# Build the horizontally shifted image copies on chip: load each pair once, reflect its edges on the Vector engine, and shift by SBUF-to-SBUF DMA

A Trainium2 kernel in raw Bass, reviewed for correctness before it was run.

## The reference

~~~python
import numpy as np
import jax
import jax.numpy as jnp
def _softmax(x, axis=-1):
    return jax.nn.softmax(x, axis=axis)
def _gelu(x):
    return jax.nn.gelu(x, approximate=True)
def _silu(x):
    return jax.nn.silu(x)
def _sigmoid(x):
    return jax.nn.sigmoid(x)
def _layernorm(x, axis=-1, eps=1e-5):
    m = jnp.mean(x, axis=axis, keepdims=True)
    v = jnp.var(x, axis=axis, keepdims=True)
    return (x - m) / jnp.sqrt(v + eps)
def _scatter_add(tgt, idx, src, axis=0):
    return tgt.at[idx].add(src)
def _segment_sum(src, seg, n):
    return jax.ops.segment_sum(src, seg, n)
kernel_name = 'mk_conv_preact_d2_conv_nchw64_704276'
def setup_inputs(seed: int = 0):
    np.random.seed(seed)
    _w = jnp.asarray
    def _rec_inputs():
        import jax
        import jax.numpy as jnp
        _gk = jax.random.key(seed)
        x = -7.109e-05 + 0.9999 * jax.random.normal(jax.random.fold_in(_gk, 1), (16, 64, 256, 256), jnp.float32)
        return x
    x = _rec_inputs()
    def _L0_conv_setup():
        import jax, jax.numpy as jnp
        import numpy as np
        B, C, H, W, K = (16, 64, 256, 256, 7)
        PAD = K // 2
        HID = C // 4
        key = jax.random.key(seed)
        k_x, k_w1, k_w2 = jax.random.split(key, 3)
        x = jax.random.normal(k_x, (B, C, H, W), dtype=jnp.float32)
        w1 = jax.random.normal(k_w1, (C, HID), dtype=jnp.float32) * (1.0 / np.sqrt(C))
        b1 = jnp.zeros((HID,), dtype=jnp.float32)
        w2 = jax.random.normal(k_w2, (HID, C * K * K), dtype=jnp.float32) * (1.0 / np.sqrt(HID))
        b2 = jnp.zeros((C * K * K,), dtype=jnp.float32)
        return {'x': x, 'w1': w1, 'b1': b1, 'w2': w2, 'b2': b2}
    _L0_conv_all = _L0_conv_setup()
    _L0_conv_in = {k: v for k, v in _L0_conv_all.items() if k in ('w1', 'b1', 'w2', 'b2', )}
    del _L0_conv_all
    def _L1_conv_setup():
        import jax, jax.numpy as jnp
        import numpy as np
        BLOCK = 8
        BIT = 8
        def _dct_mat(n=BLOCK):
            i = np.arange(n)
            k = np.arange(n)[:, None]
            D = np.cos(np.pi * (2 * i + 1) * k / (2 * n))
            s = np.full((n, 1), np.sqrt(2.0 / n))
            s[0, 0] = np.sqrt(1.0 / n)
            return jnp.asarray((D * s).astype(np.float32))
        key = jax.random.key(seed)
        k1, _ = jax.random.split(key)
        N, C, H, W = (16, 64, 256, 256)
        x = jax.random.normal(k1, (N, C, H, W), dtype=jnp.float32)
        q_table = jnp.ones((8, 8), dtype=jnp.float32)
        return {'x': x, 'q_table': q_table, 'is_encoder': 1}
    _L1_conv_all = _L1_conv_setup()
    _L1_conv_in = {k: v for k, v in _L1_conv_all.items() if k in ('q_table', )}
    del _L1_conv_all
    return {
        "x": x,
        "L0_conv_w1": _L0_conv_in["w1"],
        "L0_conv_b1": _L0_conv_in["b1"],
        "L0_conv_w2": _L0_conv_in["w2"],
        "L0_conv_b2": _L0_conv_in["b2"],
        "L1_conv_q_table": _L1_conv_in["q_table"],
    }
def reference(x, L0_conv_w1, L0_conv_b1, L0_conv_w2, L0_conv_b2, L1_conv_q_table):
    import jax
    import jax.numpy as jnp
    def _L0_conv_ref(x, w1, b1, w2, b2):
        import jax, jax.numpy as jnp
        import numpy as np
        B, C, H, W, K = (16, 64, 256, 256, 7)
        PAD = K // 2
        HID = C // 4
        b, c, h, w = x.shape
        pooled = jnp.mean(x, axis=(2, 3))
        hdn = jax.nn.gelu(pooled @ w1 + b1, approximate=False)
        weights = jax.nn.sigmoid(hdn @ w2 + b2).reshape(b * c, 1, K, K)
        xp = jnp.pad(x, ((0, 0), (0, 0), (PAD, PAD), (PAD, PAD)), mode='reflect')
        xp = xp.reshape(1, b * c, h + 2 * PAD, w + 2 * PAD)
        out = jax.lax.conv_general_dilated(xp, weights, window_strides=(1, 1), padding='VALID', dimension_numbers=('NCHW', 'OIHW', 'NCHW'), feature_group_count=b * c)
        return out.reshape(b, c, h, w)
    def _L1_conv_ref(x, q_table, is_encoder):
        import jax, jax.numpy as jnp
        import numpy as np
        BLOCK = 8
        BIT = 8
        def _dct_mat(n=BLOCK):
            i = np.arange(n)
            k = np.arange(n)[:, None]
            D = np.cos(np.pi * (2 * i + 1) * k / (2 * n))
            s = np.full((n, 1), np.sqrt(2.0 / n))
            s[0, 0] = np.sqrt(1.0 / n)
            return jnp.asarray((D * s).astype(np.float32))
        N, C, H, W = x.shape
        Hb, Wb = (H // BLOCK, W // BLOCK)
        D = _dct_mat()
        xb = x.reshape(N, C, Hb, BLOCK, Wb, BLOCK)
        q = q_table[:, None, :]
        if is_encoder:
            X = jnp.einsum('ij,ncpjqk,lk->ncpiql', D, xb, D)
            X = jnp.round(X / q)
            X = jnp.clip(X, -2 ** (BIT - 1), 2 ** (BIT - 1) - 1)
            return X.reshape(N, C, H, W)
        else:
            X = xb * q
            out = jnp.einsum('ji,ncpjqk,kl->ncpiql', D, X, D)
            return out.reshape(N, C, H, W)
    def _gn(v, G=32, eps=1e-5):
        B_, C_, H_, W_ = v.shape
        g = v.reshape(B_, G, C_ // G, H_, W_)
        m = jnp.mean(g, axis=(2, 3, 4), keepdims=True)
        s = jnp.var(g, axis=(2, 3, 4), keepdims=True)
        return ((g - m) / jnp.sqrt(s + eps)).reshape(v.shape)
    def _ln_c(v, eps=1e-6):
        m = jnp.mean(v, axis=1, keepdims=True)
        s = jnp.var(v, axis=1, keepdims=True)
        return (v - m) / jnp.sqrt(s + eps)
    def _ln_t(v, eps=1e-5):
        m = jnp.mean(v, axis=-1, keepdims=True)
        s = jnp.var(v, axis=-1, keepdims=True)
        return (v - m) / jnp.sqrt(s + eps)
    def _to_tokens(v):
        B_, C_, H_, W_ = v.shape
        return v.reshape(B_, C_, H_ * W_).transpose(0, 2, 1)
    def _from_tokens(t, like):
        B_, C_, H_, W_ = like.shape
        return t.transpose(0, 2, 1).reshape(B_, C_, H_, W_)
    x = x + _L0_conv_ref(_gn(x), L0_conv_w1, L0_conv_b1, L0_conv_w2, L0_conv_b2)
    x = x + _L1_conv_ref(_gn(x), L1_conv_q_table, 1)
    return x
_drawn_inputs = setup_inputs
def setup_inputs(seed=0):
    import zlib
    import numpy as np
    out = dict(_drawn_inputs(seed))
    spreads = {'L0_conv_b1': (0.0, 0.1), 'L0_conv_b2': (0.0, 0.1), 'L1_conv_q_table': (1.0, 0.2)}
    factors = {'L0_conv_w1': 33.651}
    for name, (base, spread) in spreads.items():
        noise = np.random.default_rng([zlib.crc32(name.encode()), seed]).standard_normal(out[name].shape)
        drawn = base * np.exp(spread * noise) if base else spread * noise
        out[name] = jnp.asarray(drawn.astype(out[name].dtype))
    for name, factor in factors.items():
        out[name] = (out[name] * factor).astype(out[name].dtype)
    return out
~~~

## The kernel before

This version passed the check below.

~~~python
from contextlib import ExitStack
import numpy as np
import concourse.bass as bass
from concourse import mybir
F32 = mybir.dt.float32
I8 = mybir.dt.int8
I32 = mybir.dt.int32
ALU = mybir.AluOpType
ACT = mybir.ActivationFunctionType
B, C, H, W = 16, 64, 256, 256
TAPS, PAD, HID = 7, 3, 16
NQ = TAPS * TAPS
EPS = 1e-5
P = 128
NCH = B * C
PAIRS = NCH // 2
BLK = 32
NBLK = H // BLK
PB = 2 * NBLK
SH = 3
HALO0 = SH * BLK
KP = HALO0 + SH * 2 * PAD
STEPS = -(-TAPS // SH)
WP = W + 2 * PAD
SLOTS = BLK + 2 * PAD
JOBS = C // 2
JS = 4
SLICES = -(-STEPS * SLOTS // JS)
NSLOT = SLICES * JS
HW = H * W
NH = 2
IMG = NH * W
DEEP = 4
GROUPS = PAIRS // DEEP
BG = JOBS // DEEP
MLP_STEPS = 8
LEAD = 2 * JOBS + MLP_STEPS
def constants():
    sel = np.zeros((NSLOT, NQ, KP), np.float32)
    def partition(shift, row):
        if row < 0:
            return HALO0 + 2 * PAD * shift + row + PAD
        if row >= BLK:
            return HALO0 + 2 * PAD * shift + PAD + row - BLK
        return BLK * shift + row
    for t in range(STEPS):
        for slot in range(SLOTS):
            edge = "top" if slot < PAD else "bottom" if slot >= PAD + BLK else ""
            m = slot if edge == "top" else slot - 2 * PAD if edge else slot - PAD
            for dy in range(TAPS):
                row = m + dy - PAD
                if edge == "top" and row < 0:
                    row = -row
                if edge == "bottom" and row >= BLK:
                    row = 2 * (BLK - 1) - row
                for s in range(SH):
                    dx = SH * t + s
                    if dx < TAPS:
                        sel[t * SLOTS + slot, dy * TAPS + dx, partition(s, row)] += 1
    sel = sel.reshape(SLICES, JS, NQ, KP).transpose(0, 2, 1, 3).reshape(SLICES, NQ, JS * KP)
    i, k = np.arange(8), np.arange(8)[:, None]
    d = np.cos(np.pi * (2 * i + 1) * k / 16) * np.where(k == 0, np.sqrt(1 / 8), np.sqrt(2 / 8))
    dct = np.kron(np.eye(P // 8), d.astype(np.float32).T).astype(np.float32)
    mask = np.zeros((P, SH, PB * PAD), np.int32)
    for p in range(KP):
        mask[p, p // BLK if p < HALO0 else (p - HALO0) // (2 * PAD)] = 1
    cols = np.zeros((P, 4 + HID), np.float32)
    cols[:, 0] = np.where(np.arange(P) % 8 == 0, -8.0, 0.0)
    cols[NQ // 2, 1] = 1.0
    cols[:HID, 4:] = np.eye(HID)
    return {"c_sel": np.ascontiguousarray(sel), "c_dct": dct, "c_mask": mask.reshape(P, -1), "c_cols": cols}
def build(nc, x, w1, b1, w2, b2, q_table, c_sel, c_dct, c_mask, c_cols, out):
    x_rows = x.rearrange("b c h w -> (b c h) w")
    out_rows = out.rearrange("b c h w -> (b c h) w")
    PR = 2 * H
    with ExitStack() as ctx:
        def sb(name, shape, dt=F32):
            return ctx.enter_context(nc.sbuf_tensor(name, shape, dt))
        def psum(name, shape):
            return ctx.enter_context(nc.psum_tensor(name, shape, F32))
        def sem(name):
            return ctx.enter_context(nc.semaphore(name))
        xb = [sb(f"xb{i}", [P, PB * WP]) for i in range(DEEP)]
        xb3 = [t[:, :].rearrange("p (j w) -> p j w", w=WP) for t in xb]
        bt = sb("bt", [P, 2 * C * NSLOT])
        bands = bt[:, :].rearrange("p (c s) -> p c s", s=NSLOT)
        stage = [sb(f"stage{i}", [P, 2, STEPS, 3, BLK]) for i in range(2)]
        sel = [sb(f"sel{i}", [NQ, JS * KP]) for i in range(2)]
        wjob = [sb(f"wjob{i}", [NQ, C]) for i in range(2)]
        v = [sb(f"v{i}", [P, 2, IMG]) for i in range(DEEP)]
        y = [sb(f"y{i}", [P, 2, IMG]) for i in range(2)]
        xq = [sb(f"xq{i}", [P, 2, IMG], I8) for i in range(2)]
        o = [sb(f"o{i}", [P, 2, IMG]) for i in range(2)]
        invq = sb("invq", [P, IMG])
        q8 = sb("q8", [P, 8])
        dct = sb("dct", [P, P])
        mask = sb("mask", [P, SH * PB * PAD], I32)
        cols = sb("cols", [P, 4 + HID])
        kern = sb("kern", [NQ, 2 * C])
        c0 = sb("c0", [P, 4 * C])
        ones = sb("ones", [P, P])
        avg = sb("avg", [P, P])
        neg1 = sb("neg1", [NQ, P])
        xs = [sb(f"xs{i}", [P, 2 * IMG]) for i in range(DEEP)]
        st = sb("st", [P, C, 6])
        mp, dm, m2, mch, gmean, rstd, pooled = (sb(n, [P, C]) for n in
                                                ("mp", "dm", "m2", "mch", "gmean", "rstd", "pooled"))
        gsum, gvar, gstd = (sb(n, [P, C // 2]) for n in ("gsum", "gvar", "gstd"))
        w1b = sb("w1b", [NQ, C, HID])
        b1b = sb("b1b", [NQ, HID])
        w2q = sb("w2q", [NQ, C, HID])
        b2s = sb("b2s", [NQ, C])
        prod = sb("prod", [NQ, C * HID])
        pre, hidden = (sb(n, [NQ, HID]) for n in ("pre", "hidden"))
        logits, sig, kmean = (sb(n, [NQ, C]) for n in ("logits", "sig", "kmean"))
        bst = [sb(f"bst{i}", [P, 2, 6]) for i in range(2)]
        mom = [sb(f"mom{i}", [P, 2]) for i in range(2)]
        gmom = [sb(f"gmom{i}", [P, 2]) for i in range(2)]
        nvar = [sb(f"nvar{i}", [P, 1]) for i in range(2)]
        var1 = [sb(f"var1{i}", [P, 1]) for i in range(2)]
        std1 = [sb(f"std1{i}", [P, 1]) for i in range(2)]
        r0 = [sb(f"r0{i}", [P, 1]) for i in range(2)]
        nt = [sb(f"nt{i}", [P, 1]) for i in range(2)]
        rstd1 = [sb(f"rstd1{i}", [P, 1]) for i in range(2)]
        dcb = [sb(f"dcb{i}", [P, 1]) for i in range(2)]
        w2s = bt[0:HID, 0:C * NQ]
        ps_conv = psum("ps_conv", [P, 2, IMG])
        ps_a = psum("ps_a", [P, 2, IMG])
        ps_b = psum("ps_b", [P, 2, IMG])
        ps_band = psum("ps_band", [P, IMG])
        ps_small = psum("ps_small", [P, IMG])
        consts_in = sem("consts_in")
        params_in = sem("params_in")
        consts_set = sem("consts_set")
        stat_in = [sem(f"stat_in{i}") for i in range(DEEP)]
        stat_read = sem("stat_read")
        w2q_product = sem("w2q_product")
        w2q_ready = sem("w2q_ready")
        invq_chain = sem("invq_chain")
        invq_ready = sem("invq_ready")
        mean_chain = sem("mean_chain")
        row_means_ready = sem("row_means_ready")
        means_product = sem("means_product")
        dev_chain = sem("dev_chain")
        deviations_ready = sem("deviations_ready")
        deviations_product = sem("deviations_product")
        var_chain = sem("var_chain")
        gvar_ready = sem("gvar_ready")
        gstd_ready = sem("gstd_ready")
        hidden_chain = sem("hidden_chain")
        pre_ready = sem("pre_ready")
        hidden_ready = sem("hidden_ready")
        logit_chain = sem("logit_chain")
        logits_ready = sem("logits_ready")
        sig_ready = sem("sig_ready")
        kernel_chain = sem("kernel_chain")
        kmean_ready = sem("kmean_ready")
        c0_product = sem("c0_product")
        c0_ready = sem("c0_ready")
        xb_zeroed = sem("xb_zeroed")
        kernels_ready = sem("kernels_ready")
        pair_in = [sem(f"pair_in{i}") for i in range(DEEP)]
        sel_in = [sem(f"sel_in{i}") for i in range(2)]
        wjob_ready = sem("wjob_ready")
        band_product = sem("band_product")
        band_stored = sem("band_stored")
        staged = sem("staged")
        waited_dve = sem("waited_dve")
        waited_pool = sem("waited_pool")
        padded = sem("padded")
        pad_step = sem("pad_step")
        conv_done = sem("conv_done")
        v_ready = sem("v_ready")
        a_done = sem("a_done")
        y_ready = sem("y_ready")
        b_done = sem("b_done")
        dc_done = sem("dc_done")
        xq_ready = sem("xq_ready")
        o_ready = sem("o_ready")
        out_sent = [sem(f"out_sent{i}") for i in range(2)]
        bst_done = sem("bst_done")
        aggr_done = sem("aggr_done")
        mom_ready = sem("mom_ready")
        gmom_product = sem("gmom_product")
        gmom_read = sem("gmom_read")
        nvar_done = sem("nvar_done")
        var1_ready = sem("var1_ready")
        std1_ready = sem("std1_ready")
        r0_done = sem("r0_done")
        nt1_done = sem("nt1_done")
        nt2_done = sem("nt2_done")
        rstd1_done = sem("rstd1_done")
        def pair_n(i):
            return i + DEEP + 1
        def chan_n(i, ch):
            return 2 * (i + DEEP) + ch + 1
        def job_n(k):
            return k + 3
        block = ctx.enter_context(nc.Block())
        @block.sync
        def _(sp):
            sp.dma_start(dct[:, :], c_dct).then_inc(consts_in, 16)
            sp.dma_start(mask[:, :], c_mask).then_inc(consts_in, 16)
            sp.dma_start(cols[:, :], c_cols).then_inc(consts_in, 16)
            for g in range(P // 8):
                sp.dma_start(q8[8 * g:8 * g + 8, :], q_table).then_inc(consts_in, 16)
            sp.dma_start(w2s, w2).then_inc(params_in, 16)
            sp.dma_start(w1b[:, :, :], w1.rearrange("(o c) h -> o c h", o=1).broadcast_to([NQ, C, HID]))\
              .then_inc(params_in, 16)
            sp.dma_start(b1b[:, :], b1.rearrange("(o h) -> o h", o=1).broadcast_to([NQ, HID])).then_inc(params_in, 16)
            with nc.allow_non_contiguous_dma(reason="a table of 3136 numbers, once"):
                sp.dma_start(b2s[:, :], b2.rearrange("(c q) -> q c", q=NQ)).then_inc(params_in, 16)
            def load_stat(j, buf):
                sp.wait_ge(stat_read, pair_n(j - DEEP))
                sp.dma_start(xs[buf][:, :].rearrange("p (u w) -> p u w", w=W),
                             x_rows[bass.ds(j * PR, PR), :].rearrange("(u p) w -> p u w", p=P))\
                  .then_inc(stat_in[buf], 16)
            def load_sel(k, par):
                sp.wait_ge(band_product, job_n(k - 2))
                sp.dma_start(sel[par][:, :], c_sel[bass.ds(k % JOBS % SLICES, 1), :, :].rearrange("o q n -> (o q) n"))\
                  .then_inc(sel_in[par], 16)
            def load_pair(i, buf):
                sp.wait_ge(conv_done, chan_n(i - DEEP, 1))
                for s in range(SH):
                    to = slice(PAD - s, PAD - s + W)
                    src = x_rows[bass.ds(i * PR, PR), :].rearrange("(j r) w -> r j w", r=BLK)
                    sp.dma_start(xb3[buf][BLK * s:BLK * (s + 1), :, to], src).then_inc(pair_in[buf], 16)
                    h0 = HALO0 + 2 * PAD * s
                    src = x_rows[bass.ds(i * PR + BLK - PAD, PR - BLK), :].rearrange("(j r) w -> r j w", r=BLK)
                    sp.dma_start(xb3[buf][h0:h0 + PAD, 1:PB, to], src[0:PAD, :, :]).then_inc(pair_in[buf], 16)
                    src = x_rows[bass.ds(i * PR + BLK, PR - BLK), :].rearrange("(j r) w -> r j w", r=BLK)
                    sp.dma_start(xb3[buf][h0 + PAD:h0 + 2 * PAD, 0:PB - 1, to], src[0:PAD, :, :])\
                      .then_inc(pair_in[buf], 16)
            def store_pair(i, par):
                sp.wait_ge(o_ready, pair_n(i))
                sp.dma_start(out_rows[bass.ds(i * PR, PR), :].rearrange("(u p) w -> p u w", p=P),
                             o[par][:, :, :].rearrange("p c (u w) -> p (c u) w", w=W)).then_inc(out_sent[par], 16)
            def step(i, buf, stat=True, behind=True, pair=True, slices=True):
                if stat:
                    load_stat(i + LEAD + DEEP - 1, (buf - 1) % DEEP)
                if behind:
                    store_pair(i - 2, buf % 2)
                if pair:
                    load_pair(i + DEEP, buf)
                if slices:
                    load_sel(i + 2 + JOBS, buf % 2)
            with sp.Fori(0, LEAD // DEEP) as n:
                for k in range(DEEP):
                    load_stat(DEEP * n + k, k)
            for k in range(DEEP - 1):
                load_stat(LEAD + k, k)
            sp.wait_ge(xb_zeroed, DEEP)
            for k in range(DEEP):
                load_pair(k, k)
            for k in range(2):
                load_sel(JOBS + k, k)
            stat_end, sel_end = PAIRS - LEAD - DEEP + 1, PAIRS - JOBS - 2
            for k in range(DEEP):
                step(k, k, behind=(k >= 2))
            with sp.Fori(1, stat_end // DEEP) as n:
                for k in range(DEEP):
                    step(DEEP * n + k, k)
            for k in range(DEEP):
                i = stat_end // DEEP * DEEP + k
                step(i, k, stat=(i < stat_end))
            with sp.Fori(stat_end // DEEP + 1, sel_end // DEEP) as n:
                for k in range(DEEP):
                    step(DEEP * n + k, k, stat=False)
            for k in range(DEEP):
                i = sel_end // DEEP * DEEP + k
                step(i, k, stat=False, slices=(i < sel_end))
            with sp.Fori(sel_end // DEEP + 1, GROUPS - 1) as n:
                for k in range(DEEP):
                    step(DEEP * n + k, k, stat=False, slices=False)
            for i in range(PAIRS - DEEP, PAIRS + 2):
                store_pair(i - 2, i % 2)
            for par in range(2):
                sp.wait_ge(out_sent[par], 16 * (PAIRS // 2 + 1))
        @block.gpsimd
        def _(pool):
            nc.gpsimd.memset(ones[:, :], 1.0).then_inc(consts_set, 1)
            nc.gpsimd.memset(avg[:, :], 1.0 / P).then_inc(consts_set, 1)
            nc.gpsimd.memset(neg1[:, :], -1.0).then_inc(consts_set, 1)
            pool.sem_inc(wjob_ready, 2)
            pool.sem_inc(staged, DEEP)
            pool.sem_inc(out_sent[0], 16)
            pool.sem_inc(out_sent[1], 16)
            for t in xb:
                nc.gpsimd.memset(t[:, :], 0.0).then_inc(xb_zeroed, 1)
            def copy_kernels(k, par):
                pool.wait_ge(kernels_ready, k // JOBS + 1)
                pool.wait_ge(band_product, job_n(k - 2))
                pool.sem_inc(waited_pool, 1)
                nc.gpsimd.tensor_copy(wjob[par][:, :], kern[:, bass.ds(k // JOBS % 2 * C, C)]).then_inc(wjob_ready, 1)
            def stage_bands(i, par):
                pool.wait_ge(conv_done, chan_n(i - 2, 1))
                pool.wait_ge(band_stored, (i // JOBS) * JOBS + (JOBS + 2))
                pool.sem_inc(waited_pool, 1)
                src = bands[0:KP, bass.ds((2 * i) % (2 * C), 2), 0:STEPS * SLOTS]\
                    .rearrange("p c (t s) -> p c t s", s=SLOTS)
                to = stage[par]
                for ch in range(2):
                    nc.gpsimd.tensor_copy(to[0:KP, ch, :, 0, 0:PAD], src[:, ch, :, 0:PAD])
                    nc.gpsimd.tensor_copy(to[0:KP, ch, :, 0, PAD:BLK], src[:, ch, :, 2 * PAD:PAD + BLK])
                    nc.gpsimd.tensor_copy(to[0:KP, ch, :, 1, :], src[:, ch, :, PAD:PAD + BLK])
                    nc.gpsimd.tensor_copy(to[0:KP, ch, :, 2, 0:BLK - PAD], src[:, ch, :, PAD:BLK])
                    last = nc.gpsimd.tensor_copy(to[0:KP, ch, :, 2, BLK - PAD:BLK], src[:, ch, :, PAD + BLK:SLOTS])
                last.then_inc(staged, 1)
            with pool.Fori(0, JOBS // 2) as n:
                for par in range(2):
                    copy_kernels(2 * n + par, par)
            with pool.Fori(0, (PAIRS - JOBS) // 2) as n:
                for par in range(2):
                    copy_kernels(2 * n + (par + JOBS), par)
                    stage_bands(2 * n + par, par)
            with pool.Fori((PAIRS - JOBS) // 2, PAIRS // 2) as n:
                for par in range(2):
                    stage_bands(2 * n + par, par)
        @block.tensor
        def _(pe):
            pe.sem_inc(conv_done, 2 * DEEP)
            pe.sem_inc(a_done, 2 * DEEP)
            pe.sem_inc(b_done, 2 * DEEP)
            pe.sem_inc(band_product, 2)
            pe.sem_inc(gmom_product, DEEP)
            pe.wait_ge(consts_set, 3)
            def mlp(b, part):
                if part == 1:
                    pe.wait_ge(row_means_ready, b + 1)
                    pe.matmul(ps_small[:, C:2 * C], avg[:, :], mp[:, :], start=True, stop=True)\
                      .then_inc(means_product, 1)
                if part == 2:
                    pe.wait_ge(deviations_ready, b + 1)
                    pe.matmul(ps_small[:, 2 * C:3 * C], ones[:, :], m2[:, :], start=True, stop=True)\
                      .then_inc(deviations_product, 1)
                if part == 6:
                    pe.wait_ge(kmean_ready, b + 1)
                    pe.matmul(ps_small[:, 3 * C:4 * C], neg1[:, :], kmean[:, :], start=True, stop=True)\
                      .then_inc(c0_product, 1)
            def band_job(k, par):
                pe.wait_ge(sel_in[par], (k // 2) * 16 + 16)
                pe.wait_ge(wjob_ready, job_n(k))
                pe.wait_ge(band_stored, job_n(k - 1))
                for s in range(JS):
                    last = pe.matmul(ps_band[0:KP, s * C:(s + 1) * C], sel[par][:, s * KP:(s + 1) * KP],
                                     wjob[par][:, :], start=True, stop=True)
                last.then_inc(band_product, 1)
            def conv(i, buf, ch):
                pe.wait_ge(v_ready, chan_n(i - 1, ch))
                order = [(1, (0, 1), 1), (2, (0, 1), 1), (0, (0,), 0), (3, (0,), 1), (0, (1,), 1), (3, (1,), 2)]
                for t in range(STEPS):
                    for c, us, kind in order:
                        j = ch * NBLK + c + 4 * us[0]
                        rhs = xb3[buf][0:KP, j:j + 4 * (len(us) - 1) + 1:4, SH * t:SH * t + W]
                        to = ps_conv[BLK * c:BLK * (c + 1), ch, us[0] * W:(us[-1] + 1) * W]
                        last = pe.matmul(to, stage[buf % 2][0:KP, ch, t, kind, :], rhs,
                                         start=(t == 0 and us[0] == 0), stop=(t == STEPS - 1),
                                         skip_group_check=True)
                last.then_inc(conv_done, 1)
            def dct_a(i, buf, ch):
                pe.wait_ge(v_ready, chan_n(i, ch))
                pe.wait_ge(y_ready, chan_n(i - 1, ch))
                for u in range(NH):
                    for wh in range(2):
                        src = v[buf][:, ch, u * W + wh * P:u * W + (wh + 1) * P]
                        to = ps_a[:, ch, (wh * NH + u) * P:(wh * NH + u + 1) * P]
                        last = pe.matmul(to, src, dct[:, :], start=True, stop=True)
                last.then_inc(a_done, 1)
            def dct_b(i, par, ch):
                pe.wait_ge(y_ready, chan_n(i, ch))
                pe.wait_ge(xq_ready, chan_n(i - 1, ch))
                for u in range(NH):
                    for wh in range(2):
                        src = y[par][:, ch, (wh * NH + u) * P:(wh * NH + u + 1) * P]
                        to = ps_b[:, ch, u * W + wh * P:u * W + (wh + 1) * P]
                        last = pe.matmul(to, src, dct[:, :], start=True, stop=True)
                last.then_inc(b_done, 1)
            def group_moments(i, par, kernels=None):
                pe.wait_ge(mom_ready, i + 1)
                pe.wait_ge(gmom_read, pair_n(i - 1))
                if kernels:
                    mlp(*kernels)
                pe.matmul(ps_small[:, 0:2], avg[:, :], mom[par][:, :], start=True, stop=True)\
                  .then_inc(gmom_product, 1)
            def step(i, buf, behind=True, jobs=True, kernels=None):
                pe.wait_ge(padded, i + 1)
                pe.wait_ge(staged, pair_n(i))
                conv(i, buf, 0)
                if behind:
                    group_moments(i - 1, 1 - buf % 2, kernels)
                if jobs:
                    band_job(i + JOBS, buf % 2)
                conv(i, buf, 1)
                if behind:
                    dct_pair(i - 1, (buf - 1) % DEEP)
            def dct_pair(i, buf):
                for ch in range(2):
                    dct_a(i, buf, ch)
                for ch in range(2):
                    dct_b(i, buf % 2, ch)
            pe.wait_ge(consts_in, 16 * (3 + P // 8))
            pe.wait_ge(params_in, 64)
            for c in range(C):
                last = pe.matmul(ps_conv[0:NQ, c // 32, (c % 32) * HID:(c % 32 + 1) * HID],
                                 w2s[:, c * NQ:(c + 1) * NQ], cols[0:HID, 4:4 + HID], start=True, stop=True)
            last.then_inc(w2q_product, 1)
            for part in range(MLP_STEPS):
                mlp(0, part)
            pe.wait_ge(w2q_ready, 1)
            with pe.Fori(0, JOBS // 2) as n:
                for par in range(2):
                    band_job(2 * n + par, par)
            for part in range(MLP_STEPS):
                mlp(1, part)
            def mlp_steps(b):
                for s in range(MLP_STEPS):
                    step(JOBS * b + (JOBS - MLP_STEPS + s), s % DEEP, kernels=(b + 2, s))
            for i in range(DEEP):
                step(i, i, i > 0)
            with pe.Fori(1, BG - MLP_STEPS // DEEP) as g:
                for k in range(DEEP):
                    step(DEEP * g + k, k)
            mlp_steps(0)
            with pe.Fori(1, B - 2) as b:
                with pe.Fori(0, BG - MLP_STEPS // DEEP) as g:
                    for k in range(DEEP):
                        step(JOBS * b + DEEP * g + k, k)
                mlp_steps(b)
            with pe.Fori((B - 2) * BG, (B - 1) * BG) as g:
                for k in range(DEEP):
                    step(DEEP * g + k, k)
            with pe.Fori((B - 1) * BG, GROUPS) as g:
                for k in range(DEEP):
                    step(DEEP * g + k, k, jobs=False)
            group_moments(PAIRS - 1, 1)
            dct_pair(PAIRS - 1, DEEP - 1)
        @block.scalar
        def _(act):
            act.sem_inc(v_ready, 2 * DEEP)
            act.sem_inc(y_ready, 2 * DEEP)
            act.sem_inc(band_stored, 2)
            def mlp(b, part):
                if part == 2:
                    act.wait_ge(gvar_ready, b + 1)
                    nc.scalar.activation(gstd[:, :], gvar[:, :], ACT.Sqrt).then_inc(gstd_ready, 1)
                if part == 3:
                    act.wait_ge(pre_ready, b + 1)
                    nc.scalar.activation(hidden[:, :], pre[:, :], ACT.Gelu).then_inc(hidden_ready, 1)
                if part == 4:
                    act.wait_ge(logits_ready, b + 1)
                    nc.scalar.activation(sig[:, :], logits[:, :], ACT.Sigmoid).then_inc(sig_ready, 1)
            def load_sel(k, par):
                act.wait_ge(band_product, job_n(k - 2))
                act.dma_start(sel[par][:, :], c_sel[bass.ds(k % JOBS % SLICES, 1), :, :].rearrange("o q n -> (o q) n"))\
                   .then_inc(sel_in[par], 16)
            def store_bands(k, guard):
                act.wait_ge(band_product, job_n(k))
                if guard is not None:
                    act.wait_ge(staged, pair_n(guard))
                to = bands[0:KP, bass.ds(((k // JOBS) % 2) * C, C), bass.ds(k % JOBS % SLICES * JS, JS)]
                nc.scalar.activation(to, ps_band[0:KP, 0:JS * C].rearrange("p (s c) -> p c s", c=C), ACT.Identity)\
                  .then_inc(band_stored, 1)
            def read_conv(i, buf, ch):
                act.wait_ge(conv_done, chan_n(i, ch))
                if ch == 0:
                    act.wait_ge(c0_ready, i // JOBS + 1)
                act.wait_ge(o_ready, pair_n(i - DEEP))
                nc.scalar.activation(v[buf][:, ch, :], ps_conv[:, ch, :], ACT.Identity,
                                     bias=c0[:, bass.ds((2 * i + ch) % (4 * C), 1)]).then_inc(v_ready, 1)
            def read_a(i, par, ch):
                act.wait_ge(a_done, chan_n(i, ch))
                act.wait_ge(b_done, chan_n(i - 2, ch))
                nc.scalar.activation(y[par][:, ch, :], ps_a[:, ch, :], ACT.Identity).then_inc(y_ready, 1)
            def sqrt(i, par):
                act.wait_ge(var1_ready, i + 1)
                nc.scalar.activation(std1[par][:, :], var1[par][:, :], ACT.Sqrt).then_inc(std1_ready, 1)
            def step(i, buf, behind=True, jobs=True, kernels=None):
                read_conv(i, buf, 0)
                if jobs:
                    store_bands(i + JOBS, i)
                read_conv(i, buf, 1)
                if behind:
                    sqrt(i - 1, 1 - buf % 2)
                    for ch in range(2):
                        read_a(i - 1, 1 - buf % 2, ch)
                if kernels:
                    mlp(*kernels)
            for k in range(2):
                load_sel(k, k)
            act.wait_ge(w2q_product, 1)
            nc.scalar.activation(w2q[:, :, :].rearrange("q c h -> q (c h)"),
                                 ps_conv[0:NQ, :, :].rearrange("q k n -> q (k n)"), ACT.Identity)\
              .then_inc(w2q_ready, 1)
            for part in range(MLP_STEPS):
                mlp(0, part)
            with act.Fori(0, JOBS // 2 - 1) as n:
                for par in range(2):
                    store_bands(2 * n + par, None)
                    load_sel(2 * n + (par + 2), par)
            for par in range(2):
                store_bands(JOBS - 2 + par, None)
            for part in range(MLP_STEPS):
                mlp(1, part)
            def mlp_steps(b):
                for s in range(MLP_STEPS):
                    step(JOBS * b + (JOBS - MLP_STEPS + s), s % DEEP, kernels=(b + 2, s))
            for i in range(DEEP):
                step(i, i, i > 0)
            with act.Fori(1, BG - MLP_STEPS // DEEP) as g:
                for k in range(DEEP):
                    step(DEEP * g + k, k)
            mlp_steps(0)
            with act.Fori(1, B - 2) as b:
                with act.Fori(0, BG - MLP_STEPS // DEEP) as g:
                    for k in range(DEEP):
                        step(JOBS * b + DEEP * g + k, k)
                mlp_steps(b)
            with act.Fori((B - 2) * BG, (B - 1) * BG) as g:
                for k in range(DEEP):
                    step(DEEP * g + k, k)
            with act.Fori((B - 1) * BG, GROUPS) as g:
                for k in range(DEEP):
                    step(DEEP * g + k, k, jobs=False)
            sqrt(PAIRS - 1, 1)
            for ch in range(2):
                read_a(PAIRS - 1, 1, ch)
        @block.vector
        def _(dve):
            dve.sem_inc(xq_ready, 2 * DEEP)
            dve.sem_inc(o_ready, DEEP)
            dve.sem_inc(gmom_read, DEEP)
            dve.sem_inc(stat_read, DEEP)
            v_ = nc.vector
            pairs = lambda t: t[:, :].rearrange("p (g k) -> p g k", k=2)
            def chain(done, b, steps):
                def link(ins):
                    made.append(ins)
                    assert len(made) <= steps
                    ins.then_inc(done, 1)
                    dve.wait_ge(done, steps * b + len(made))
                made = []
                return link
            def stats(j, buf):
                dve.wait_ge(stat_in[buf], j // DEEP * 16 + 16)
                for ch in range(2):
                    last = v_.bn_stats(st[:, bass.ds(j % JOBS * 2 + ch, 1), :].rearrange("p o s -> p (o s)"),
                                       xs[buf][:, ch * IMG:(ch + 1) * IMG])
                last.then_inc(stat_read, 1)
            def mlp(b, part):
                if part == 0:
                    dve.wait_ge(stat_read, b * JOBS + (JOBS + DEEP))
                    mean_e, m2_e, mean_o, m2_o = (st[:, :, k] for k in (1, 2, 4, 5))
                    link = chain(mean_chain, b, 5)
                    link(v_.tensor_tensor(dm[:, :], mean_e, mean_o, ALU.subtract))
                    link(v_.tensor_tensor(dm[:, :], dm[:, :], dm[:, :], ALU.mult))
                    link(v_.tensor_tensor(m2[:, :], m2_e, m2_o, ALU.add))
                    link(v_.scalar_tensor_tensor(m2[:, :], dm[:, :], IMG / 4.0, m2[:, :], ALU.mult, ALU.add))
                    link(v_.tensor_tensor(mp[:, :], mean_e, mean_o, ALU.add))
                    v_.tensor_scalar(mp[:, :], mp[:, :], 0.5, None, ALU.mult).then_inc(row_means_ready, 1)
                if part == 1:
                    dve.wait_ge(means_product, b + 1)
                    dve.wait_ge(row_means_ready, b + 1)
                    link = chain(dev_chain, b, 6)
                    link(v_.tensor_copy(mch[:, :], ps_small[:, C:2 * C]))
                    link(v_.tensor_tensor(gsum[:, :], pairs(mch)[:, :, 0], pairs(mch)[:, :, 1], ALU.add))
                    for k in range(2):
                        link(v_.tensor_scalar(pairs(gmean)[:, :, k], gsum[:, :], 0.5, None, ALU.mult))
                    link(v_.tensor_tensor(dm[:, :], mp[:, :], gmean[:, :], ALU.subtract))
                    link(v_.tensor_tensor(dm[:, :], dm[:, :], dm[:, :], ALU.mult))
                    v_.scalar_tensor_tensor(m2[:, :], dm[:, :], float(IMG), m2[:, :], ALU.mult, ALU.add)\
                      .then_inc(deviations_ready, 1)
                if part == 2:
                    dve.wait_ge(deviations_product, b + 1)
                    dve.wait_ge(deviations_ready, b + 1)
                    link = chain(var_chain, b, 2)
                    link(v_.tensor_copy(dm[:, :], ps_small[:, 2 * C:3 * C]))
                    link(v_.tensor_tensor(gsum[:, :], pairs(dm)[:, :, 0], pairs(dm)[:, :, 1], ALU.add))
                    v_.tensor_scalar(gvar[:, :], gsum[:, :], 1.0 / (2 * HW), EPS, ALU.mult, ALU.add)\
                      .then_inc(gvar_ready, 1)
                if part == 3:
                    dve.wait_ge(gstd_ready, b + 1)
                    dve.wait_ge(gvar_ready, b + 1)
                    link = chain(hidden_chain, b, 11)
                    link(v_.reciprocal(gstd[:, :], gstd[:, :]))
                    link(v_.tensor_tensor(gsum[:, :], gstd[:, :], gstd[:, :], ALU.mult))
                    link(v_.tensor_tensor(gsum[:, :], gsum[:, :], gvar[:, :], ALU.mult))
                    link(v_.tensor_scalar(gsum[:, :], gsum[:, :], -0.5, 1.5, ALU.mult, ALU.add))
                    link(v_.tensor_tensor(gsum[:, :], gsum[:, :], gstd[:, :], ALU.mult))
                    for k in range(2):
                        link(v_.tensor_scalar(pairs(rstd)[:, :, k], gsum[:, :], 1.0, None, ALU.mult))
                    link(v_.tensor_tensor(pooled[:, :], mch[:, :], gmean[:, :], ALU.subtract))
                    link(v_.tensor_tensor(pooled[:, :], pooled[:, :], rstd[:, :], ALU.mult))
                    by_unit = prod[:, :].rearrange("q (h c) -> q h c", c=C)
                    link(v_.tensor_tensor(by_unit, w1b[:, :, :].rearrange("q c h -> q h c"),
                                          pooled[0:NQ, :].unsqueeze(1).broadcast_to([NQ, HID, C]), ALU.mult))
                    link(v_.tensor_reduce(pre[:, :], by_unit, mybir.AxisListType.X, ALU.add))
                    v_.tensor_tensor(pre[:, :], pre[:, :], b1b[:, :], ALU.add).then_inc(pre_ready, 1)
                if part == 4:
                    dve.wait_ge(hidden_ready, b + 1)
                    link = chain(logit_chain, b, 2)
                    by_channel = prod[:, :].rearrange("q (c h) -> q c h", h=HID)
                    link(v_.tensor_tensor(by_channel, w2q[:, :, :],
                                          hidden[:, :].unsqueeze(1).broadcast_to([NQ, C, HID]), ALU.mult))
                    link(v_.tensor_reduce(logits[:, :], by_channel, mybir.AxisListType.X, ALU.add))
                    v_.tensor_tensor(logits[:, :], logits[:, :], b2s[:, :], ALU.add).then_inc(logits_ready, 1)
                if part == 5:
                    dve.wait_ge(sig_ready, b + 1)
                    link = chain(kernel_chain, b, 1)
                    link(v_.tensor_tensor(sig[:, :], sig[:, :], rstd[0:NQ, :], ALU.mult))
                    v_.tensor_tensor(kmean[:, :], sig[:, :], gmean[0:NQ, :], ALU.mult).then_inc(kmean_ready, 1)
                    v_.tensor_scalar(kern[:, bass.ds(b % 2 * C, C)], sig[:, :], cols[0:NQ, 1:2], None, ALU.add)\
                      .then_inc(kernels_ready, 1)
                if part == 6:
                    dve.wait_ge(c0_product, b + 1)
                    v_.tensor_copy(c0[:, bass.ds(b % 4 * C, C)], ps_small[:, 3 * C:4 * C]).then_inc(c0_ready, 1)
            masks = mask[0:KP, :].rearrange("p (s j) -> p s j", s=SH)
            def pad(i, buf):
                n = i // DEEP
                dve.wait_ge(pair_in[buf], n * (16 * 3 * SH) + 16 * 3 * SH)
                dve.sem_inc(waited_dve, 1)
                t = xb3[buf][0:KP, :, :]
                def reflect(s, at_, width, start):
                    m = masks[:, s, 0:PB * width].rearrange("p (j w) -> p j w", w=width)
                    return v_.copy_predicated(t[:, :, at_:at_ + width], m, t[:, :, start:start - width:-1])
                for k in range(SH):
                    s = SH - 1 - k
                    last = reflect(s, 0, PAD - s, 2 * (PAD - s))
                    edge = PAD - k + W
                    last_tap = max(dx for dx in range(TAPS) if dx % SH == k)
                    last = reflect(k, edge, W + last_tap - k - edge, edge - 2)
                    if k < SH - 1:
                        last.then_inc(pad_step, 1)
                        dve.wait_ge(pad_step, (SH - 1) * i + (k + 1))
                        dve.sem_inc(waited_dve, 1)
                last.then_inc(padded, 1)
            def moments(i, buf):
                par = buf % 2
                for ch in range(2):
                    dve.wait_ge(v_ready, chan_n(i, ch))
                    last = v_.bn_stats(bst[par][:, ch, :], v[buf][:, ch, :])
                last.then_inc(bst_done, 1)
                dve.wait_ge(bst_done, i + 1)
                dve.sem_inc(waited_dve, 1)
                v_.bn_aggr(mom[par][:, :], bst[par][:, :, :].rearrange("p c s -> p (c s)")).then_inc(aggr_done, 1)
                dve.wait_ge(aggr_done, i + 1)
                v_.scalar_tensor_tensor(mom[par][:, 1:2], mom[par][:, 0:1], mom[par][:, 0:1], mom[par][:, 1:2],
                                        ALU.mult, ALU.add).then_inc(mom_ready, 1)
            def variance(i, par):
                dve.wait_ge(gmom_product, pair_n(i))
                v_.tensor_copy(gmom[par][:, :], ps_small[:, 0:2]).then_inc(gmom_read, 1)
                dve.wait_ge(gmom_read, pair_n(i))
                v_.tensor_scalar(dcb[par][:, :], cols[:, 0:1], gmom[par][:, 0:1], None, ALU.mult)
                v_.scalar_tensor_tensor(nvar[par][:, :], gmom[par][:, 0:1], gmom[par][:, 0:1], gmom[par][:, 1:2],
                                        ALU.mult, ALU.subtract).then_inc(nvar_done, 1)
                dve.wait_ge(nvar_done, i + 1)
                v_.tensor_scalar(var1[par][:, :], nvar[par][:, :], -1.0, EPS, ALU.mult, ALU.add).then_inc(var1_ready, 1)
            def inverse_deviation(i, par):
                dve.wait_ge(std1_ready, i + 1)
                v_.reciprocal(r0[par][:, :], std1[par][:, :]).then_inc(r0_done, 1)
                dve.wait_ge(r0_done, i + 1)
                v_.scalar_tensor_tensor(nt[par][:, :], r0[par][:, :], r0[par][:, 0:1], var1[par][:, :],
                                        ALU.mult, ALU.mult).then_inc(nt1_done, 1)
                dve.wait_ge(nt1_done, i + 1)
                v_.tensor_scalar(nt[par][:, :], nt[par][:, :], -0.5, 1.5, ALU.mult, ALU.add).then_inc(nt2_done, 1)
                dve.wait_ge(nt2_done, i + 1)
                v_.tensor_tensor(rstd1[par][:, :], r0[par][:, :], nt[par][:, :], ALU.mult).then_inc(rstd1_done, 1)
            def quantize(i, par):
                for ch in range(2):
                    dve.wait_ge(b_done, chan_n(i, ch))
                    dc = ps_b[:, ch, 0:IMG:8]
                    v_.tensor_scalar(dc, dc, dcb[par][:, 0:1], None, ALU.add).then_inc(dc_done, 1)
                    dve.wait_ge(dc_done, 2 * i + (ch + 1))
                    if ch == 0:
                        dve.wait_ge(rstd1_done, i + 1)
                    v_.scalar_tensor_tensor(xq[par][:, ch, :], ps_b[:, ch, :], rstd1[par][:, 0:1], invq[:, :],
                                            ALU.mult, ALU.mult).then_inc(xq_ready, 1)
            def add(i, buf):
                par = buf % 2
                dve.wait_ge(xq_ready, chan_n(i, 1))
                dve.wait_ge(out_sent[par], (i // 2) * 16 + 16)
                v_.tensor_tensor(o[par][:, :, :], xq[par][:, :, :], v[buf][:, :, :], ALU.add).then_inc(o_ready, 1)
            def finish(i, buf):
                inverse_deviation(i, buf % 2)
                quantize(i, buf % 2)
                add(i, buf)
            def step(i, buf, behind=2, stat=True, ahead=True, kernels=None):
                if behind > 1:
                    finish(i - 2, (buf - 2) % DEEP)
                if behind > 0:
                    variance(i - 1, 1 - buf % 2)
                if kernels:
                    mlp(*kernels)
                if stat:
                    stats(i + LEAD, buf)
                if ahead:
                    pad(i + 2, (buf + 2) % DEEP)
                moments(i, buf)
            def mlp_steps(b, stat=True):
                for s in range(MLP_STEPS):
                    step(JOBS * b + (JOBS - MLP_STEPS + s), s % DEEP, stat=stat, kernels=(b + 2, s))
            dve.wait_ge(params_in, 64)
            dve.wait_ge(consts_in, 16 * (3 + P // 8))
            link = chain(invq_chain, 0, 1)
            link(v_.reciprocal(q8[:, :], q8[:, :]))
            for n in range(IMG // 8):
                last = v_.tensor_copy(invq[:, 8 * n:8 * n + 8], q8[:, :])
            last.then_inc(invq_ready, 1)
            for b in range(2):
                with dve.Fori(b * BG, (b + 1) * BG) as g:
                    for k in range(DEEP):
                        stats(DEEP * g + k, k)
                if b == 0:
                    dve.wait_ge(w2q_ready, 1)
                for part in range(MLP_STEPS):
                    mlp(b, part)
            with dve.Fori(2 * BG, LEAD // DEEP) as g:
                for k in range(DEEP):
                    stats(DEEP * g + k, k)
            dve.wait_ge(invq_ready, 1)
            pad(0, 0)
            pad(1, 1)
            for i in range(DEEP):
                step(i, i, i)
            with dve.Fori(1, BG - MLP_STEPS // DEEP) as g:
                for k in range(DEEP):
                    step(DEEP * g + k, k)
            mlp_steps(0)
            with dve.Fori(1, B - 3) as b:
                with dve.Fori(0, BG - MLP_STEPS // DEEP) as g:
                    for k in range(DEEP):
                        step(JOBS * b + DEEP * g + k, k)
                mlp_steps(b)
            with dve.Fori((B - 3) * BG, (B - 2) * BG - MLP_STEPS // DEEP) as g:
                for k in range(DEEP):
                    step(DEEP * g + k, k)
            mlp_steps(B - 3, stat=False)
            with dve.Fori((B - 2) * BG, GROUPS - 1) as g:
                for k in range(DEEP):
                    step(DEEP * g + k, k, stat=False)
            for k in range(DEEP):
                step(PAIRS - DEEP + k, k, stat=False, ahead=(k + 2 < DEEP))
            finish(PAIRS - 2, DEEP - 2)
            variance(PAIRS - 1, 1)
            finish(PAIRS - 1, DEEP - 1)
_INS = ["x", "L0_conv_w1", "L0_conv_b1", "L0_conv_w2", "L0_conv_b2", "L1_conv_q_table"]
def kernel(**inputs):
    import concourse.bacc as _bacc
    from concourse.bass_utils import run_bass_kernel_spmd as _run
    nc = _bacc.Bacc("TRN2", target_bir_lowering=False, num_devices=1)
    arrays, args = {}, []
    for name, a in [(n, inputs[n]) for n in _INS] + list(constants().items()):
        a = np.ascontiguousarray(a)
        arrays[f"in_{name}"] = a
        args.append(nc.dram_tensor(f"in_{name}", a.shape, mybir.dt.from_np(a.dtype), kind="ExternalInput").ap())
    args.append(nc.dram_tensor("out_0", (B, C, H, W), F32, kind="ExternalOutput").ap())
    build(nc, *args)
    r = _run(nc, [arrays], core_ids=[0])
    return r.results[0]["out_0"]
~~~

## The change

The convolution needs three copies of each image pair, shifted by 0, 1 and 2 columns, stacked over the partitions. Instead of reading each pair from DRAM three times and mending every copy with masked copies, the new code loads only the unshifted copy. The Vector engine fills the three reflected columns on each side with plain copies, and the sync queue then copies the padded rows to the other partition groups at a flat offset of one or two elements. This cuts DRAM traffic and removes the mask table and the chained predicated copies.

~~~diff
--- before.py
+++ after.py
@@ -60,17 +60,14 @@
     sel = sel.reshape(SLICES, JS, NQ, KP).transpose(0, 2, 1, 3).reshape(SLICES, NQ, JS * KP)
     i, k = np.arange(8), np.arange(8)[:, None]
     d = np.cos(np.pi * (2 * i + 1) * k / 16) * np.where(k == 0, np.sqrt(1 / 8), np.sqrt(2 / 8))
     dct = np.kron(np.eye(P // 8), d.astype(np.float32).T).astype(np.float32)
-    mask = np.zeros((P, SH, PB * PAD), np.int32)
-    for p in range(KP):
-        mask[p, p // BLK if p < HALO0 else (p - HALO0) // (2 * PAD)] = 1
     cols = np.zeros((P, 4 + HID), np.float32)
     cols[:, 0] = np.where(np.arange(P) % 8 == 0, -8.0, 0.0)
     cols[NQ // 2, 1] = 1.0
     cols[:HID, 4:] = np.eye(HID)
-    return {"c_sel": np.ascontiguousarray(sel), "c_dct": dct, "c_mask": mask.reshape(P, -1), "c_cols": cols}
-def build(nc, x, w1, b1, w2, b2, q_table, c_sel, c_dct, c_mask, c_cols, out):
+    return {"c_sel": np.ascontiguousarray(sel), "c_dct": dct, "c_cols": cols}
+def build(nc, x, w1, b1, w2, b2, q_table, c_sel, c_dct, c_cols, out):
     x_rows = x.rearrange("b c h w -> (b c h) w")
     out_rows = out.rearrange("b c h w -> (b c h) w")
     PR = 2 * H
     with ExitStack() as ctx:
@@ -93,9 +90,8 @@
         o = [sb(f"o{i}", [P, 2, IMG]) for i in range(2)]
         invq = sb("invq", [P, IMG])
         q8 = sb("q8", [P, 8])
         dct = sb("dct", [P, P])
-        mask = sb("mask", [P, SH * PB * PAD], I32)
         cols = sb("cols", [P, 4 + HID])
         kern = sb("kern", [NQ, 2 * C])
         c0 = sb("c0", [P, 4 * C])
         ones = sb("ones", [P, P])
@@ -167,9 +163,9 @@
         staged = sem("staged")
         waited_dve = sem("waited_dve")
         waited_pool = sem("waited_pool")
         padded = sem("padded")
-        pad_step = sem("pad_step")
+        shifted = [sem(f"shifted{i}") for i in range(DEEP)]
         conv_done = sem("conv_done")
         v_ready = sem("v_ready")
         a_done = sem("a_done")
         y_ready = sem("y_ready")
@@ -199,9 +195,8 @@
         block = ctx.enter_context(nc.Block())
         @block.sync
         def _(sp):
             sp.dma_start(dct[:, :], c_dct).then_inc(consts_in, 16)
-            sp.dma_start(mask[:, :], c_mask).then_inc(consts_in, 16)
             sp.dma_start(cols[:, :], c_cols).then_inc(consts_in, 16)
             for g in range(P // 8):
                 sp.dma_start(q8[8 * g:8 * g + 8, :], q_table).then_inc(consts_in, 16)
             sp.dma_start(w2s, w2).then_inc(params_in, 16)
@@ -220,25 +215,30 @@
                 sp.dma_start(sel[par][:, :], c_sel[bass.ds(k % JOBS % SLICES, 1), :, :].rearrange("o q n -> (o q) n"))\
                   .then_inc(sel_in[par], 16)
             def load_pair(i, buf):
                 sp.wait_ge(conv_done, chan_n(i - DEEP, 1))
-                for s in range(SH):
-                    to = slice(PAD - s, PAD - s + W)
-                    src = x_rows[bass.ds(i * PR, PR), :].rearrange("(j r) w -> r j w", r=BLK)
-                    sp.dma_start(xb3[buf][BLK * s:BLK * (s + 1), :, to], src).then_inc(pair_in[buf], 16)
-                    h0 = HALO0 + 2 * PAD * s
-                    src = x_rows[bass.ds(i * PR + BLK - PAD, PR - BLK), :].rearrange("(j r) w -> r j w", r=BLK)
-                    sp.dma_start(xb3[buf][h0:h0 + PAD, 1:PB, to], src[0:PAD, :, :]).then_inc(pair_in[buf], 16)
-                    src = x_rows[bass.ds(i * PR + BLK, PR - BLK), :].rearrange("(j r) w -> r j w", r=BLK)
-                    sp.dma_start(xb3[buf][h0 + PAD:h0 + 2 * PAD, 0:PB - 1, to], src[0:PAD, :, :])\
-                      .then_inc(pair_in[buf], 16)
+                to = slice(PAD, PAD + W)
+                src = x_rows[bass.ds(i * PR, PR), :].rearrange("(j r) w -> r j w", r=BLK)
+                sp.dma_start(xb3[buf][0:BLK, :, to], src).then_inc(pair_in[buf], 16)
+                src = x_rows[bass.ds(i * PR + BLK - PAD, PR - BLK), :].rearrange("(j r) w -> r j w", r=BLK)
+                sp.dma_start(xb3[buf][HALO0:HALO0 + PAD, 1:PB, to], src[0:PAD, :, :]).then_inc(pair_in[buf], 16)
+                src = x_rows[bass.ds(i * PR + BLK, PR - BLK), :].rearrange("(j r) w -> r j w", r=BLK)
+                sp.dma_start(xb3[buf][HALO0 + PAD:HALO0 + 2 * PAD, 0:PB - 1, to], src[0:PAD, :, :])\
+                  .then_inc(pair_in[buf], 16)
+            def shift_pair(i, buf):
+                sp.wait_ge(padded, i + 1)
+                for s in range(1, SH):
+                    for rows, first in ((BLK, 0), (2 * PAD, HALO0)):
+                        sp.dma_start(xb[buf][first + rows * s:first + rows * (s + 1), 0:PB * WP - s],
+                                     xb[buf][first:first + rows, s:PB * WP]).then_inc(shifted[buf], 16)
             def store_pair(i, par):
                 sp.wait_ge(o_ready, pair_n(i))
                 sp.dma_start(out_rows[bass.ds(i * PR, PR), :].rearrange("(u p) w -> p u w", p=P),
                              o[par][:, :, :].rearrange("p c (u w) -> p (c u) w", w=W)).then_inc(out_sent[par], 16)
             def step(i, buf, stat=True, behind=True, pair=True, slices=True):
                 if stat:
                     load_stat(i + LEAD + DEEP - 1, (buf - 1) % DEEP)
+                shift_pair(i + 1, (buf + 1) % DEEP)
                 if behind:
                     store_pair(i - 2, buf % 2)
                 if pair:
                     load_pair(i + DEEP, buf)
@@ -253,8 +253,9 @@
             for k in range(DEEP):
                 load_pair(k, k)
             for k in range(2):
                 load_sel(JOBS + k, k)
+            shift_pair(0, 0)
             stat_end, sel_end = PAIRS - LEAD - DEEP + 1, PAIRS - JOBS - 2
             for k in range(DEEP):
                 step(k, k, behind=(k >= 2))
             with sp.Fori(1, stat_end // DEEP) as n:
@@ -272,8 +273,10 @@
             with sp.Fori(sel_end // DEEP + 1, GROUPS - 1) as n:
                 for k in range(DEEP):
                     step(DEEP * n + k, k, stat=False, slices=False)
             for i in range(PAIRS - DEEP, PAIRS + 2):
+                if i + 1 < PAIRS:
+                    shift_pair(i + 1, (i + 1) % DEEP)
                 store_pair(i - 2, i % 2)
             for par in range(2):
                 sp.wait_ge(out_sent[par], 16 * (PAIRS // 2 + 1))
         @block.gpsimd
@@ -382,9 +385,9 @@
                     mlp(*kernels)
                 pe.matmul(ps_small[:, 0:2], avg[:, :], mom[par][:, :], start=True, stop=True)\
                   .then_inc(gmom_product, 1)
             def step(i, buf, behind=True, jobs=True, kernels=None):
-                pe.wait_ge(padded, i + 1)
+                pe.wait_ge(shifted[buf], i // DEEP * (16 * 2 * (SH - 1)) + 16 * 2 * (SH - 1))
                 pe.wait_ge(staged, pair_n(i))
                 conv(i, buf, 0)
                 if behind:
                     group_moments(i - 1, 1 - buf % 2, kernels)
@@ -397,9 +400,9 @@
                 for ch in range(2):
                     dct_a(i, buf, ch)
                 for ch in range(2):
                     dct_b(i, buf % 2, ch)
-            pe.wait_ge(consts_in, 16 * (3 + P // 8))
+            pe.wait_ge(consts_in, 16 * (2 + P // 8))
             pe.wait_ge(params_in, 64)
             for c in range(C):
                 last = pe.matmul(ps_conv[0:NQ, c // 32, (c % 32) * HID:(c % 32 + 1) * HID],
                                  w2s[:, c * NQ:(c + 1) * NQ], cols[0:HID, 4:4 + HID], start=True, stop=True)
@@ -612,27 +615,14 @@
                       .then_inc(kernels_ready, 1)
                 if part == 6:
                     dve.wait_ge(c0_product, b + 1)
                     v_.tensor_copy(c0[:, bass.ds(b % 4 * C, C)], ps_small[:, 3 * C:4 * C]).then_inc(c0_ready, 1)
-            masks = mask[0:KP, :].rearrange("p (s j) -> p s j", s=SH)
             def pad(i, buf):
-                n = i // DEEP
-                dve.wait_ge(pair_in[buf], n * (16 * 3 * SH) + 16 * 3 * SH)
-                dve.sem_inc(waited_dve, 1)
-                t = xb3[buf][0:KP, :, :]
-                def reflect(s, at_, width, start):
-                    m = masks[:, s, 0:PB * width].rearrange("p (j w) -> p j w", w=width)
-                    return v_.copy_predicated(t[:, :, at_:at_ + width], m, t[:, :, start:start - width:-1])
-                for k in range(SH):
-                    s = SH - 1 - k
-                    last = reflect(s, 0, PAD - s, 2 * (PAD - s))
-                    edge = PAD - k + W
-                    last_tap = max(dx for dx in range(TAPS) if dx % SH == k)
-                    last = reflect(k, edge, W + last_tap - k - edge, edge - 2)
-                    if k < SH - 1:
-                        last.then_inc(pad_step, 1)
-                        dve.wait_ge(pad_step, (SH - 1) * i + (k + 1))
-                        dve.sem_inc(waited_dve, 1)
+                dve.wait_ge(pair_in[buf], i // DEEP * (16 * 3) + 16 * 3)
+                for first, rows in ((0, BLK), (HALO0, 2 * PAD)):
+                    t = xb3[buf][first:first + rows, :, :]
+                    v_.tensor_copy(t[:, :, 0:PAD], t[:, :, 2 * PAD:PAD:-1])
+                    last = v_.tensor_copy(t[:, :, PAD + W:WP], t[:, :, PAD + W - 2:W - 2:-1])
                 last.then_inc(padded, 1)
             def moments(i, buf):
                 par = buf % 2
                 for ch in range(2):
@@ -698,9 +688,9 @@
             def mlp_steps(b, stat=True):
                 for s in range(MLP_STEPS):
                     step(JOBS * b + (JOBS - MLP_STEPS + s), s % DEEP, stat=stat, kernels=(b + 2, s))
             dve.wait_ge(params_in, 64)
-            dve.wait_ge(consts_in, 16 * (3 + P // 8))
+            dve.wait_ge(consts_in, 16 * (2 + P // 8))
             link = chain(invq_chain, 0, 1)
             link(v_.reciprocal(q8[:, :], q8[:, :]))
             for n in range(IMG // 8):
                 last = v_.tensor_copy(invq[:, 8 * n:8 * n + 8], q8[:, :])
~~~

## The check

The check is the build for the chip, then a run in the instruction-level simulator with its race detector on. The run must end, and the outputs must be finite and agree with the reference within bounds. The ways it can end:

A. it passes
B. a data race: two accesses to the same memory (SBUF, PSUM or DRAM) that nothing orders, a PSUM bank conflict among them
C. a semaphore race: a wait that different increments can meet, or an increment or clear that is not ordered with a wait and can change what the wait sees
D. deadlock or hang: instructions wait on each other for ever, whether the build finds the cycle, the simulator stops, or the run times out
E. NaN or inf turns up in an output or on the way
F. wrong values: finite, but they differ from the reference by more than the check allows
G. a read of memory that was never written or still holds another tile's data, or an access out of bounds
H. the build refuses the kernel: no space, an operand or instruction that the hardware rules do not allow, or a check of the builder such as low-precision accumulation
I. the chip stops the program with an error

## The review, before the run

**Reflection indices.** `t[:, :, 2 * PAD:PAD:-1]` reads columns 6, 5, 4 into 0, 1, 2. `t[:, :, PAD + W - 2:W - 2:-1]` reads 257, 256, 255 into 259, 260, 261. Both match reflect padding with data in columns 3 to 258. Sources and destinations are disjoint, so the four copies need no wait between them. They start at partitions 0 and 96, with 32 and 6 partitions. Safe.

**Shift.** Destination `0:PB * WP - s` takes source `s:PB * WP`, so copy s holds padded column w + s at column w, as before. The last s columns of each row take the next row's first columns. The convolution reads them only at t = 2, for taps 7 and 8, where `if dx < TAPS` leaves the weights zero. The last s elements of the flat row keep the `memset` zeros. Every value is finite and every byte is written. Groups 0:32 to 32:64 and 64:96, and 96:102 to 102:108 and 108:114, do not overlap.

**xb between engines.** The order for one buffer is a single ring:
- Load DMAs complete on `pair_in`, and DVE waits for them in `pad`.
- DVE increments `padded`, and SP waits in `shift_pair`.
- Shift DMAs complete on `shifted[buf]`, and PE waits before `conv`.
- PE increments `conv_done`, and SP waits in `load_pair(i + DEEP)`.

PE no longer waits on `padded`, but the order from DVE to PE follows through SP and the DMA. The next load over partitions 0:32 comes after the shift has finished reading, because PE passed `shifted` before `conv_done`. Shift writes to 32:96 and 102:114 come after the previous conv's reads by the same path. The initial zeros are ordered by `sp.wait_ge(xb_zeroed, DEEP)`. Only the last of the four copies increments `padded`; in-order completion on one engine was already relied on, for example by `stats`.

**Counts.** `pair_in` gets 3 DMAs of 16 per pair, and the wait is 48(n+1). `shifted[buf]` gets 2 × 2 DMAs, and the wait is 64(n+1). The next round cannot add to either before its wait has passed. `consts_in` now gets 2 + 16 DMAs, and both waits say `2 + P // 8`. The `constants()` order matches the `build` arguments.

**Trips.** `shift_pair(0, 0)` runs before the loop. Steps 0 to 507 shift 1 to 508, and the tail shifts 509 to 511 under `if i + 1 < PAIRS`. Each pair is shifted once, with buffer index i mod 4.

**Deadlock.** SP step i waits for `pad(i + 1)`, which DVE runs in step i-1.
- That step first needs `finish(i-3)`, so `b_done(i-3)` from PE step i-2, and `out_sent` from the store of i-5.
- It needs `variance(i-2)`, so PE step i-1, so `shifted(i-1)`, which SP issued in step i-2.
- It needs the load of pair i+1, issued in SP step i-3.

All of these precede the wait. The shift is placed before `store_pair(i - 2)`, which needs DVE step i; no cycle forms. At the end, `pad(510)` and `pad(511)` run in DVE steps 508 and 509, and SP has already issued `shifted(508)` and `shifted(509)` for the PE steps they depend on. At the start, pads 0 and 1 depend on the loads of pairs 0 and 1 and the preliminary statistics.

**Self-waits removed.** The `pad_step` waits are gone. The other DVE read-after-write pairs in a step keep their own waits, among them `bst_done`, `aggr_done`, `gmom_read`, `nvar_done`, `rstd1_done`, `dc_done`, `xq_ready`. A plain `tensor_copy` directly after a wait already occurs in `variance`.

**Build.** Shift rows are 16,764 and 16,760 bytes, 32 or 6 rows, far below the descriptor limit in the Trainium skill's page "DMA: Bandwidth & Descriptors", and 4-byte aligned. There are three more semaphores, about 72 in all, and less SBUF.

**Least trusted place.** The new `tensor_copy` reads and writes interleaved parts of the same rows with a negative step, and a coarse overlap check could refuse it. The exact elements are disjoint, and the same slices were accepted in the predicated copies.

A 86%, B 5%, C 2%, D 2%, E 0.5%, F 1.5%, G 1%, H 1.5%, I 0.5%.

Forecast: A

## The result

The version passed the check.

## Why

The version passed. It adds one link to the chain around each `xb` buffer, the shift DMAs between the Vector engine's padding and PE, and the new link is waited for at both ends.

**The ring around `xb[buf]`.**
- The three loads add 48 to `pair_in[buf]`, and DVE waits for `i // DEEP * (16 * 3) + 16 * 3`.
- The last reflecting copy increments `padded`, and SP runs `sp.wait_ge(padded, i + 1)` before the shifts.
- The four shifts add 64 to `shifted[buf]`, and PE waits for 64 per round.
- `conv_done` lets `load_pair(i + DEEP)` start.

PE no longer waits on `padded`, but `shifted` follows it. A reload cannot overtake a shift still reading partitions 0:32 or 96:102, since `conv_done` comes after PE's wait on `shifted`. Had PE kept its wait on `padded` in place of the one on `shifted`, it could read groups that the shift DMAs were still writing: a race (not run).

**Totals.** Four DMAs share one semaphore, yet PE waits for their full sum. Nothing of the next round can add to it before that wait has passed. `consts_in` receives 18 × 16 = 288, and both waits ask for `16 * (2 + P // 8)` = 288. A wait left at 3 would ask for 304 and never end (not run).

**Values.** Copy s holds padded column w + s at column w. At t = 2 the convolution reads columns 6 to 261, so copy 1 at column 261 and copy 2 at 260 and 261 hold the next row's start. Those are taps 7 and 8, which `if dx < TAPS` leaves at weight zero. The last of the 16 rows in a partition has no next row: its last s elements in copy s are never shifted into and keep the zeros from `memset`. Without it, the convolution would read memory that was never written (not run).

**Bounds.** `0:PB * WP - s` and `s:PB * WP` have equal lengths, 4,191 or 4,190 elements, and stay in the row. The reflecting slices are the old ones for s = 0 on the left and k = 0 on the right.

**Progress.** In SP step i the shift of pair i+1 waits for `pad(i + 1)`, which DVE runs in step i-1. That DVE step needs PE no later than step i-1. PE step i-1 needs `shifted` for pair i-1, issued in SP step i-2. Pair i+1 was loaded in SP step i-3. Had the shift reached four pairs ahead from the same place, it would wait for a pair whose load stands later in the same SP step, and SP would stop (not run).

**Each pair once.** `shift_pair(0, 0)` covers pair 0, steps 0 to 507 cover 1 to 508, and the tail covers 509 to 511.

**Not settled.** No run leaves out a single part, so the pass does not show which of these orderings is indispensable. Only the last of the four reflecting copies increments `padded`; the pass fits in-order completion on DVE, which `stats` also relied on. No time was measured.

## On a chip

The code signals `padded` from the last of four Vector copies only, and the skill's Vector engine page warns that the flush between two Vector instructions is not a data-visibility fence. That page measures reads by a following Vector instruction, not a DMA released by a later copy's semaphore, so nothing shown settles this point on a chip. The wait for the full 64 on `shifted[buf]` agrees with the DMA page, where only the full count means that all data has landed.

## The review in hindsight

The forecast of A was right. What decided it was writing out the ring for one buffer, from load to pad to shift to convolution to reload. That ring showed that PE's dropped wait on `padded` was still covered and that each semaphore's total met its wait.

The deadlock part has a real gap. It lists `finish(i-3)`, `variance(i-2)` and the load as what DVE needs before `pad(i + 1)`, but the step also runs `mlp(*kernels)` and `stats` (for pair i-1+LEAD) in between. In the eight kernel steps, `mlp` waits on PE and ACT, for example on `means_product`. These hold by the same argument, since PE's part sits in its step i-1, ACT's results come from an earlier step and the load for `stats` was issued by SP step i-4, but the review did not say so.

The place it trusted least, the reversed `tensor_copy` inside one row, was rightly judged: the element ranges are disjoint and the build took it.

## What to carry to other kernels

When a shared buffer gets a new producer stage, redraw the whole ring for one buffer and check that every dropped wait is implied by the new one, the reload's included. When several DMAs share a semaphore, wait for their full sum and show that the next round cannot add to it first. When a flat shift fills a row's end from the start of the next row, find which weights meet those columns and check that the values there are written and finite. For deadlock, list every wait that precedes the signal in the producer's step, the rarely run branches too.
